# First full raw-Bass version of the fused GNN + top-2 MoE kernel: five engine programs with per-engine loops, hand-counted semaphores, a four-slot adjacency ring and a grouped FFN tail

A Trainium2 kernel in raw Bass, reviewed for correctness before it was run.

## The reference

~~~python
import numpy as np
import jax
import jax.numpy as jnp
def _softmax(x, axis=-1):
    return jax.nn.softmax(x, axis=axis)
def _gelu(x):
    return jax.nn.gelu(x, approximate=True)
def _silu(x):
    return jax.nn.silu(x)
def _sigmoid(x):
    return jax.nn.sigmoid(x)
def _layernorm(x, axis=-1, eps=1e-05):
    m = jnp.mean(x, axis=axis, keepdims=True)
    v = jnp.var(x, axis=axis, keepdims=True)
    return (x - m) / jnp.sqrt(v + eps)
def _scatter_add(tgt, idx, src, axis=0):
    return tgt.at[idx].add(src)
def _segment_sum(src, seg, n):
    return jax.ops.segment_sum(src, seg, n)
kernel_name = 'mk_adj_ffn_d1_adj_r2_ceec9e'
def setup_inputs(seed: int=0):
    np.random.seed(seed)
    _w = jnp.asarray
    def _rec_inputs():
        import jax
        import jax.numpy as jnp
        _gk = jax.random.key(seed)
        x = -0.0005207 + 1.001 * jax.random.normal(jax.random.fold_in(_gk, 1), (8192, 128), jnp.float32)
        _a = jax.random.bernoulli(jax.random.fold_in(_gk, 2), 0.00195312, (8192, 8192))
        _a = jnp.logical_or(_a, jnp.swapaxes(_a, -1, -2))
        _a = jnp.logical_or(_a, jnp.eye(8192, dtype=bool))
        _af = _a.astype(jnp.float32)
        _af = _af * jax.random.uniform(jax.random.fold_in(_gk, 3), (8192, 8192), jnp.float32, 0.05, 2.05)
        adj = _af
        return (x, adj)
    x, adj = _rec_inputs()
    def _L0_gnn_setup():
        import jax, jax.numpy as jnp
        import numpy as np
        N = 4096
        D = 128
        CUTOFF = 1.0
        MU = 1.0
        SIGMA = 0.5
        def sensitivity(r, mu, sigma):
            return jnp.exp(-(1.0 / r - 1.0 / mu) ** 2 / (2.0 * sigma * sigma))
        key = jax.random.key(seed)
        k_z, k_d, k_w = jax.random.split(key, 3)
        z = jax.random.normal(k_z, (N, D), dtype=jnp.float32)
        dist_matrix = jax.random.uniform(k_d, (N, N), dtype=jnp.float32) * 2.0 + 0.05
        W = jax.random.normal(k_w, (D, D), dtype=jnp.float32)
        B = jnp.zeros((D,), dtype=jnp.float32)
        return {'z': z, 'dist_matrix': dist_matrix, 'W': W, 'B': B}
    _L0_gnn_all = _L0_gnn_setup()
    _L0_gnn_in = {k: v for k, v in _L0_gnn_all.items() if k in ('W', 'B')}
    del _L0_gnn_all
    def _L0_ffn_setup():
        import jax, jax.numpy as jnp
        import numpy as np
        B, S, H, F, E, K = (8, 2048, 128, 256, 16, 2)
        EPS = 1e-05
        key = jax.random.key(seed)
        ks = jax.random.split(key, 9)
        sc = 0.02
        return {'x': jax.random.normal(ks[0], (B, S, H), dtype=jnp.float32), 'gate_w': jax.random.normal(ks[1], (H, E), dtype=jnp.float32) * sc, 'gate_b': jnp.zeros((E,), dtype=jnp.float32), 'w1': jax.random.normal(ks[2], (E, H, F), dtype=jnp.float32) * sc, 'b1': jnp.zeros((E, F), dtype=jnp.float32), 'w2': jax.random.normal(ks[3], (E, F, H), dtype=jnp.float32) * sc, 'b2': jnp.zeros((E, H), dtype=jnp.float32), 'gamma': jnp.ones((H,), dtype=jnp.float32), 'beta': jnp.zeros((H,), dtype=jnp.float32)}
    _L0_ffn_all = _L0_ffn_setup()
    _L0_ffn_in = {k: v for k, v in _L0_ffn_all.items() if k in ('gate_w', 'gate_b', 'w1', 'b1', 'w2', 'b2', 'gamma', 'beta')}
    del _L0_ffn_all
    return {'x': x, 'adj': adj, 'L0_gnn_W': _L0_gnn_in['W'], 'L0_gnn_B': _L0_gnn_in['B'], 'L0_ffn_gate_w': _L0_ffn_in['gate_w'], 'L0_ffn_gate_b': _L0_ffn_in['gate_b'], 'L0_ffn_w1': _L0_ffn_in['w1'], 'L0_ffn_b1': _L0_ffn_in['b1'], 'L0_ffn_w2': _L0_ffn_in['w2'], 'L0_ffn_b2': _L0_ffn_in['b2'], 'L0_ffn_gamma': _L0_ffn_in['gamma'], 'L0_ffn_beta': _L0_ffn_in['beta']}
def reference(x, adj, L0_gnn_W, L0_gnn_B, L0_ffn_gate_w, L0_ffn_gate_b, L0_ffn_w1, L0_ffn_b1, L0_ffn_w2, L0_ffn_b2, L0_ffn_gamma, L0_ffn_beta):
    import jax
    import jax.numpy as jnp
    def _L0_gnn_ref(z, dist_matrix, W, B):
        import jax, jax.numpy as jnp
        import numpy as np
        N = 4096
        D = 128
        CUTOFF = 1.0
        MU = 1.0
        SIGMA = 0.5
        def sensitivity(r, mu, sigma):
            return jnp.exp(-(1.0 / r - 1.0 / mu) ** 2 / (2.0 * sigma * sigma))
        msg = z @ W + B
        sens = sensitivity(dist_matrix, MU, SIGMA)
        weights = jnp.where(dist_matrix < CUTOFF, sens, 0.0)
        return weights @ msg
    def _L0_ffn_ref(x, gate_w, gate_b, w1, b1, w2, b2, gamma, beta):
        import jax, jax.numpy as jnp
        import numpy as np
        B, S, H, F, E, K = (8, 2048, 128, 256, 16, 2)
        EPS = 1e-05
        gate_logits = x @ gate_w + gate_b
        topk_vals, topk_idx = jax.lax.top_k(gate_logits, K)
        topk_w = jax.nn.softmax(topk_vals, axis=-1)
        h = jax.nn.relu(jnp.einsum('bsh,ehf->bsef', x, w1) + b1)
        expert_out = jnp.einsum('bsef,efh->bseh', h, w2) + b2
        sel = jnp.take_along_axis(expert_out, topk_idx[:, :, :, None], axis=2)
        moe = jnp.sum(topk_w[..., None] * sel, axis=2)
        y = x + moe
        mu = jnp.mean(y, axis=-1, keepdims=True)
        var = jnp.var(y, axis=-1, keepdims=True)
        return (y - mu) / jnp.sqrt(var + EPS) * gamma + beta
    x = x + _L0_gnn_ref(_layernorm(x, axis=-1), adj, L0_gnn_W, L0_gnn_B)
    x = x + _L0_ffn_ref(_layernorm(x, axis=-1)[None], L0_ffn_gate_w, L0_ffn_gate_b, L0_ffn_w1, L0_ffn_b1, L0_ffn_w2, L0_ffn_b2, L0_ffn_gamma, L0_ffn_beta)[0]
    return x
_drawn_inputs = setup_inputs
def setup_inputs(seed=0):
    import zlib
    import numpy as np
    out = dict(_drawn_inputs(seed))
    spreads = {'L0_gnn_B': (0.0, 0.335),
     'L0_ffn_gate_b': (0.0, 0.8),
     'L0_ffn_b1': (0.0, 2.0),
     'L0_ffn_b2': (0.0, 2.0),
     'L0_ffn_gamma': (1.0, 0.6),
     'L0_ffn_beta': (0.0, 0.8)}
    factors = {'L0_ffn_gate_w': 8.0, 'L0_ffn_w1': 8.0, 'L0_ffn_w2': 8.0}
    for name, (base, spread) in spreads.items():
        noise = np.random.default_rng([zlib.crc32(name.encode()), seed]).standard_normal(out[name].shape)
        drawn = base * np.exp(spread * noise) if base else spread * noise
        out[name] = jnp.asarray(drawn.astype(out[name].dtype))
    for name, factor in factors.items():
        out[name] = (out[name] * factor).astype(out[name].dtype)
    return out
~~~

## The kernel

A first version; none has passed the check yet.

The kernel streams the 8192×8192 adjacency through a four-slot SBUF ring. It forms the edge weights with a mask, Ln, Exp, a square, a turn on TensorE and a final Exp, and accumulates them against a resident `msg` in one PSUM bank. Each group of 512 rows then gets its residual, layer norm, top-2 gating, sixteen experts and a closing layer norm. Every engine runs its own `Fori` over the groups, and running semaphore counts of the form base plus step order the engines without barriers.

~~~python
import concourse.bass as bass
from concourse import mybir
from contextlib import ExitStack
F32 = mybir.dt.float32
I32 = mybir.dt.int32
U32 = mybir.dt.uint32
ALU = mybir.AluOpType
ACT = mybir.ActivationFunctionType
P = 128
EPS = 1e-5
TINY = 1e-18
RSQRT_BITS = 1597463007.0
RSQRT_STEPS = 3
def gnn_moe_kernel(nc, x, adj, gnn_w, gnn_b, gate_w, gate_b, w1, b1, w2, b2, gamma, beta, out):
    N, D = x.shape
    E, _, F = w1.shape
    FT = F // P
    TB = 4
    ROWS = TB * P
    GROUPS = N // ROWS
    JC = 1024
    CHUNKS = N // JC
    RING = 4
    PAIRS = JC // (2 * P)
    PPG = CHUNKS * PAIRS
    WSLOTS = 4
    HALF = TB // 2
    adj_v = adj.rearrange("(g b p) j -> p g b j", b=TB, p=P)
    out_v = out.rearrange("(g b p) d -> p g b d", b=TB, p=P)
    x_v = x.rearrange("(t p) d -> p t d", p=P)
    ctx = ExitStack()
    with ctx:
        def sb(name, shape, dt=F32):
            return ctx.enter_context(nc.sbuf_tensor(name, shape, dt))
        def sem(name):
            return ctx.enter_context(nc.semaphore(name))
        chunk = sb("chunk", [P, RING, TB, JC])
        wT = sb("wT", [P, WSLOTS, 2 * ROWS])
        msg = sb("msg", [P, N // P, D])
        xs = sb("xs", [P, N // P, D])
        w1s = sb("w1s", [P, E, F])
        w2s = sb("w2s", [P, E, FT, D])
        b1s = sb("b1s", [P, E, FT])
        b2s = sb("b2s", [E, D])
        gws = sb("gws", [P, E])
        wgs = sb("wgs", [P, D])
        bg_bc = sb("bg_bc", [P, D])
        gb_bc = sb("gb_bc", [P, E])
        gamma_bc = sb("gamma_bc", [P, D])
        beta_bc = sb("beta_bc", [P, D])
        ident = sb("ident", [P, P])
        tiny = sb("tiny", [P, 1])
        minus2 = sb("minus2", [P, 1])
        iota_e = sb("iota_e", [P, E])
        accT = sb("accT", [P, ROWS])
        x1 = sb("x1", [P, TB, D])
        y = sb("y", [P, TB, D])
        yT = sb("yT", [P, ROWS])
        h = sb("h", [P, 2, FT, ROWS])
        fin = sb("fin", [P, TB, D])
        stats = sb("stats", [P, TB, 6])
        mv = sb("mv", [P, TB, 2])
        var = sb("var", [P, TB])
        rstd = sb("rstd", [P, TB])
        nt = sb("nt", [P, TB])
        logits = sb("logits", [P, TB, E])
        top8 = sb("top8", [P, TB, 8])
        idx8 = sb("idx8", [P, TB, 8], U32)
        idxf = sb("idxf", [P, TB, 2])
        dv = sb("dv", [P, TB])
        ed = sb("ed", [P, TB])
        p1 = sb("p1", [P, TB])
        p2 = sb("p2", [P, TB])
        ga = sb("ga", [P, TB, E])
        gates = sb("gates", [P, TB, E])
        gatesT = sb("gatesT", [E, ROWS])
        tp = [ctx.enter_context(nc.psum_tensor(f"tp{i}", [P, 2 * ROWS], F32)) for i in range(2)]
        acc = ctx.enter_context(nc.psum_tensor("acc", [P, ROWS], F32))
        yp = [ctx.enter_context(nc.psum_tensor(f"yp{i}", [P, ROWS], F32)) for i in range(2)]
        misc = ctx.enter_context(nc.psum_tensor("misc", [P, ROWS], F32))
        loaded = [sem(f"chunk_loaded{i}") for i in range(RING)]
        weights_in = sem("weights_in")
        x_in = sem("x_in")
        masked = sem("masked")
        logged = sem("logged")
        inverted = sem("inverted")
        squared = sem("squared")
        turned = sem("turned")
        weighted = sem("weighted")
        added = sem("added")
        accT_out = sem("accT_out")
        const_ok = sem("const_ok")
        vec = sem("vector_step")
        sca = sem("scalar_step")
        ln_ready = sem("ln_ready")
        misc_full = sem("misc_full")
        misc_read = sem("misc_read")
        hid_full = sem("hid_full")
        hid_act = sem("hid_act")
        y_full = sem("y_full")
        y_read = sem("y_read")
        diff_ready = sem("diff_ready")
        exp_ready = sem("exp_ready")
        fin_ready = sem("fin_ready")
        stored = sem("stored")
        block = ctx.enter_context(nc.Block())
        W_DMAS = 11
        MISC = 5
        SETUP_MISC = 2
        @block.sync
        def _(sp):
            sp.dma_start(xs[:, :, :], x_v).then_inc(x_in, 16)
            def load(g, c):
                sp.dma_start(chunk[:, c % RING, :, :],
                             adj_v[:, g, :, c * JC:(c + 1) * JC]).then_inc(loaded[c % RING], 16)
            for dst, src in ((wgs[:, :], gnn_w), (gws[:, :], gate_w),
                             (w1s[:, :, :], w1.rearrange("e h f -> h e f")),
                             (w2s[:, :, :, :], w2.rearrange("e (t f) h -> f e t h", t=FT)),
                             (b2s[:, :], b2),
                             (bg_bc[:, :], gnn_b.rearrange("(a d) -> a d", a=1).partition_broadcast(P)),
                             (gb_bc[:, :], gate_b.rearrange("(a d) -> a d", a=1).partition_broadcast(P)),
                             (gamma_bc[:, :], gamma.rearrange("(a d) -> a d", a=1).partition_broadcast(P)),
                             (beta_bc[:, :], beta.rearrange("(a d) -> a d", a=1).partition_broadcast(P))):
                sp.dma_start(dst, src).then_inc(weights_in, 16)
            for t in range(FT):
                with nc.allow_non_contiguous_dma(reason="one word per partition, once"):
                    sp.dma_start(b1s[:, :, t:t + 1],
                                 b1[:, t * P:(t + 1) * P].rearrange("e (f a) -> f e a", a=1)).then_inc(weights_in, 16)
            for c in range(RING):
                load(0, c)
            def group(g, last):
                for c in range(CHUNKS):
                    if last and c + RING >= CHUNKS:
                        break
                    sp.wait_ge(turned, (g * CHUNKS + c + 1) * PAIRS)
                    n = c + RING
                    load(g + n // CHUNKS, n % CHUNKS)
            with sp.Fori(0, GROUPS - 1) as g:
                group(g, False)
            group(GROUPS - 1, True)
        @block.gpsimd
        def _(pool):
            pool.memset(ident[:, :], 0.0).then_inc(const_ok, 1)
            pool.memset(tiny[:, :], TINY).then_inc(const_ok, 1)
            pool.iota(iota_e[:, :], pattern=[[1, E]], base=0, channel_multiplier=0,
                      allow_small_or_imprecise_dtypes=True).then_inc(const_ok, 1)
            pool.wait_ge(const_ok, 3)
            pool.affine_select(out=ident[:, :], in_=ident[:, :], compare_op=ALU.not_equal, fill=1.0,
                               base=0, pattern=[[-1, P]], channel_multiplier=1).then_inc(const_ok, 1)
            pool.sem_inc(stored, 16)
            with pool.Fori(0, GROUPS) as g:
                pool.wait_ge(fin_ready, g + 1)
                pool.dma_start(out_v[:, g, :, :], fin[:, :, :]).then_inc(stored, 16)
            pool.wait_ge(stored, (GROUPS + 1) * 16)
        @block.scalar
        def _(act):
            act.preload_act_table_set("natural_log_exp_and_others")
            act.sem_inc(weighted, 2)
            act.wait_ge(const_ok, 5)
            def half(c, hb):
                return chunk[:, c % RING, hb * HALF:(hb + 1) * HALF, :]
            def log_half(g, c, hb):
                act.wait_ge(masked, (g * CHUNKS + c) * 2 + hb + 1)
                act.activation(half(c, hb), half(c, hb), ACT.Ln, bias=tiny[:, 0:1]).then_inc(logged, 1)
            def invert_half(g, c, hb):
                act.wait_ge(logged, (g * CHUNKS + c) * 2 + hb + 1)
                act.activation(half(c, hb), half(c, hb), ACT.Exp, scale=-1.0).then_inc(inverted, 1)
            def weigh(g, m):
                act.wait_ge(turned, g * PPG + m + 1)
                act.wait_ge(added, g * PPG + m + 1)
                act.activation(wT[:, m % WSLOTS, :], tp[m % 2][:, :], ACT.Exp, bias=minus2[:, 0:1],
                               scale=-2.0).then_inc(weighted, 1)
            def group(g, last):
                for c in range(CHUNKS):
                    n = c + 2
                    ahead = [lambda: log_half(g + n // CHUNKS, n % CHUNKS, 0),
                             lambda: log_half(g + n // CHUNKS, n % CHUNKS, 1),
                             lambda: invert_half(g + n // CHUNKS, n % CHUNKS, 0),
                             lambda: invert_half(g + n // CHUNKS, n % CHUNKS, 1)]
                    for k in range(PAIRS):
                        weigh(g, c * PAIRS + k)
                        if not (last and n >= CHUNKS):
                            ahead[k]()
                act.wait_ge(diff_ready, g + 1)
                act.activation(ed[:, :], dv[:, :], ACT.Exp).then_inc(exp_ready, 1)
                for e in range(E):
                    act.wait_ge(hid_full, g * E + e + 1)
                    act.wait_ge(y_full, g * E + e + 1)
                    act.activation(h[:, e % 2, 0, :], tp[e % 2][:, 0:ROWS], ACT.Relu,
                                   bias=b1s[:, e, 0:1]).then_inc(hid_act, 1)
            for c in range(2):
                for hb in range(2):
                    log_half(0, c, hb)
                for hb in range(2):
                    invert_half(0, c, hb)
            with act.Fori(0, GROUPS - 1) as g:
                group(g, False)
            group(GROUPS - 1, True)
        @block.vector
        def _(dve):
            steps = [0]
            def plain_next():
                dve.wait_ge(const_ok, 5)
            def link(ins, base, plain=False):
                steps[0] += 1
                ins.then_inc(vec, 1)
                if plain:
                    plain_next()
                dve.wait_ge(vec, base + steps[0])
            def half(c, hb):
                return chunk[:, c % RING, hb * HALF:(hb + 1) * HALF, :]
            def mask_half(g, c, hb):
                if hb == 0:
                    dve.wait_ge(loaded[c % RING], (g * (CHUNKS // RING) + c // RING + 1) * 16)
                dve.scalar_tensor_tensor(out=half(c, hb), in0=half(c, hb), scalar=1.0, in1=half(c, hb),
                                         op0=ALU.is_lt, op1=ALU.mult).then_inc(masked, 1)
            def square_half(g, c, hb):
                dve.wait_ge(inverted, (g * CHUNKS + c) * 2 + hb + 1)
                dve.scalar_tensor_tensor(out=half(c, hb), in0=half(c, hb), scalar=2.0, in1=half(c, hb),
                                         op0=ALU.subtract, op1=ALU.mult).then_inc(squared, 1)
            def rows_norm(src, dst, base, last_inc=None):
                for b in range(TB):
                    ins = dve.bn_stats(stats[:, b, :], src[:, b, :])
                link(ins, base, plain=True)
                for b in range(TB):
                    ins = dve.bn_aggr(mv[:, b, :], stats[:, b, :])
                link(ins, base)
                link(dve.tensor_scalar(var[:, :], mv[:, :, 1], EPS, None, ALU.add), base)
                link(dve.tensor_scalar(rstd[:, :].bitcast(I32), var[:, :].bitcast(I32), -0.5, RSQRT_BITS,
                                       ALU.mult, ALU.add), base)
                for _ in range(RSQRT_STEPS):
                    link(dve.tensor_tensor(nt[:, :], rstd[:, :], rstd[:, :], ALU.mult), base)
                    link(dve.tensor_tensor(nt[:, :], nt[:, :], var[:, :], ALU.mult), base)
                    link(dve.tensor_scalar(nt[:, :], nt[:, :], -0.5, 1.5, ALU.mult, ALU.add), base)
                    link(dve.tensor_tensor(rstd[:, :], rstd[:, :], nt[:, :], ALU.mult), base)
                for b in range(TB):
                    ins = dve.tensor_scalar(dst[:, b, :], src[:, b, :], mv[:, b, 0:1], rstd[:, b:b + 1],
                                            ALU.subtract, ALU.mult)
                if last_inc is None:
                    link(ins, base)
                else:
                    ins.then_inc(last_inc, 1)
            dve.memset(minus2[:, :], -2.0).then_inc(const_ok, 1)
            dve.wait_ge(const_ok, 5)
            dve.wait_ge(x_in, 16)
            dve.wait_ge(weights_in, W_DMAS * 16)
            SETUP_STEPS = 4 + 4 * RSQRT_STEPS
            with dve.Fori(0, GROUPS) as g:
                base = g * SETUP_STEPS
                steps[0] = 0
                rows_norm(xs[:, bass.ds(g * TB, TB), :], y, base, ln_ready)
                dve.wait_ge(misc_full, g * SETUP_MISC + 1)
                dve.tensor_copy(yT[:, :], misc[:, :]).then_inc(misc_read, 1)
                dve.wait_ge(misc_full, g * SETUP_MISC + 2)
                for b in range(TB):
                    ins = dve.tensor_tensor(msg[:, bass.ds(g * TB + b, 1), :].rearrange("p a d -> p (a d)"),
                                            misc[:, b * D:(b + 1) * D], bg_bc[:, :], ALU.add)
                ins.then_inc(misc_read, 1)
            for c in range(3):
                for hb in range(2):
                    mask_half(0, c, hb)
            for hb in range(2):
                square_half(0, 0, hb)
            SETUP_ALL = GROUPS * SETUP_STEPS
            POST_STEPS = 2 * (3 + 4 * RSQRT_STEPS) + 1 + 14
            def group(g, last):
                base = SETUP_ALL + g * POST_STEPS
                steps[0] = 0
                for c in range(CHUNKS):
                    for hb in range(2):
                        if not (last and c + 1 >= CHUNKS):
                            square_half(g + (c + 1) // CHUNKS, (c + 1) % CHUNKS, hb)
                    for hb in range(2):
                        if not (last and c + 3 >= CHUNKS):
                            mask_half(g + (c + 3) // CHUNKS, (c + 3) % CHUNKS, hb)
                results = SETUP_MISC * GROUPS + g * MISC
                dve.wait_ge(added, (g + 1) * PPG + WSLOTS)
                dve.tensor_copy(accT[:, :], acc[:, :]).then_inc(accT_out, 1)
                dve.wait_ge(misc_full, results + 1)
                dve.tensor_tensor(x1[:, :, :], misc[:, :].rearrange("p (b d) -> p b d", b=TB),
                                  xs[:, bass.ds(g * TB, TB), :], ALU.add).then_inc(misc_read, 1)
                dve.wait_ge(misc_read, 1 + results + 1)
                rows_norm(x1, y, base, ln_ready)
                dve.wait_ge(misc_full, results + 2)
                dve.tensor_copy(yT[:, :], misc[:, :]).then_inc(misc_read, 1)
                dve.wait_ge(misc_full, results + 3)
                for b in range(TB):
                    ins = dve.tensor_tensor(logits[:, b, :], misc[:, b * E:(b + 1) * E], gb_bc[:, :], ALU.add)
                ins.then_inc(misc_read, 1)
                plain_next()
                dve.wait_ge(misc_read, 1 + results + 3)
                for b in range(TB):
                    ins = dve.max(top8[:, b, :], logits[:, b, :])
                link(ins, base, plain=True)
                for b in range(TB):
                    ins = dve.max_index(idx8[:, b, :], top8[:, b, :], logits[:, b, :])
                link(ins, base)
                dve.tensor_tensor(dv[:, :], top8[:, :, 1], top8[:, :, 0], ALU.subtract).then_inc(diff_ready, 1)
                link(dve.tensor_copy(idxf[:, :, :], idx8[:, :, 0:2]), base)
                dve.wait_ge(exp_ready, g + 1)
                link(dve.tensor_scalar(p1[:, :], ed[:, :], 1.0, None, ALU.add), base)
                link(dve.reciprocal(p1[:, :], p1[:, :]), base)
                link(dve.tensor_tensor(p2[:, :], ed[:, :], p1[:, :], ALU.mult), base)
                for b in range(TB):
                    dve.tensor_scalar(ga[:, b, :], iota_e[:, :], idxf[:, b, 0:1], p1[:, b:b + 1],
                                      ALU.is_equal, ALU.mult)
                    ins = dve.tensor_scalar(gates[:, b, :], iota_e[:, :], idxf[:, b, 1:2], p2[:, b:b + 1],
                                            ALU.is_equal, ALU.mult)
                link(ins, base)
                dve.tensor_tensor(gates[:, :, :], gates[:, :, :], ga[:, :, :], ALU.add).then_inc(ln_ready, 1)
                dve.wait_ge(misc_full, results + 4)
                dve.tensor_copy(gatesT[:, :], misc[0:E, :]).then_inc(misc_read, 1)
                dve.wait_ge(misc_full, results + 5)
                dve.tensor_tensor(y[:, :, :], y[:, :, :], misc[:, :].rearrange("p (b d) -> p b d", b=TB),
                                  ALU.add).then_inc(misc_read, 1)
                dve.wait_ge(misc_read, 1 + results + 5)
                def combine(e):
                    dve.wait_ge(y_full, g * E + e + 1 + 2)
                    dve.wait_ge(y_read, g * E + e + 2)
                    for b in range(TB):
                        ins = dve.scalar_tensor_tensor(out=y[:, b, :], in0=yp[e % 2][:, b * D:(b + 1) * D],
                                                       scalar=gates[:, b, e:e + 1], in1=y[:, b, :],
                                                       op0=ALU.mult, op1=ALU.add)
                    ins.then_inc(y_read, 1)
                for e in range(E):
                    dve.wait_ge(hid_full, g * E + e + 1)
                    dve.wait_ge(y_full, g * E + e + 1)
                    dve.tensor_scalar(h[:, e % 2, 1, :], tp[e % 2][:, ROWS:2 * ROWS], b1s[:, e, 1:2], 0.0,
                                      ALU.add, ALU.max).then_inc(hid_act, 1)
                    if e:
                        combine(e - 1)
                combine(E - 1)
                dve.wait_ge(y_read, (g + 1) * E + 2)
                rows_norm(y, y, base)
                def wide(t):
                    return t[:, :].unsqueeze(1).to_broadcast([P, TB, D])
                link(dve.tensor_tensor(y[:, :, :], y[:, :, :], wide(gamma_bc), ALU.mult), base)
                link(dve.tensor_tensor(y[:, :, :], y[:, :, :], wide(beta_bc), ALU.add), base)
                dve.wait_ge(stored, (g + 1) * 16)
                dve.tensor_tensor(fin[:, :, :], y[:, :, :], x1[:, :, :], ALU.add).then_inc(fin_ready, 1)
                print("steps", steps[0], POST_STEPS)
            dve.sem_inc(y_read, 2)
            with dve.Fori(0, GROUPS - 1) as g:
                group(g, False)
            group(GROUPS - 1, True)
        @block.tensor
        def _(pe):
            pe.sem_inc(added, WSLOTS)
            pe.sem_inc(y_full, 2)
            pe.wait_ge(const_ok, 5)
            pe.wait_ge(weights_in, W_DMAS * 16)
            def turn_rows(src):
                for b in range(TB):
                    ins = pe.transpose(misc[0:src.shape[2], b * P:(b + 1) * P], src[:, b, :], ident[:, :])
                ins.then_inc(misc_full, 1)
            with pe.Fori(0, GROUPS) as g:
                pe.wait_ge(ln_ready, g + 1)
                turn_rows(y)
                pe.wait_ge(misc_read, g * SETUP_MISC + 1)
                for b in range(TB):
                    ins = pe.matmul(misc[:, b * D:(b + 1) * D], yT[:, b * P:(b + 1) * P], wgs[:, :],
                                    start=True, stop=True)
                ins.then_inc(misc_full, 1)
                pe.wait_ge(misc_read, g * SETUP_MISC + 2)
            def group(g, last):
                def products(m):
                    pe.wait_ge(weighted, g * PPG + m + 1 + 2)
                    for k in range(2):
                        n = 2 * m + k
                        ins = pe.matmul(acc[:, :], msg[:, n, :], wT[:, m % WSLOTS, k * ROWS:(k + 1) * ROWS],
                                        start=(n == 0), stop=(n == 2 * PPG - 1))
                    ins.then_inc(added, 1)
                for m in range(PPG):
                    c, k = divmod(m, PAIRS)
                    if k == 0:
                        pe.wait_ge(squared, (g * CHUNKS + c + 1) * 2)
                    pe.wait_ge(weighted, g * PPG + m + 1)
                    for t in range(2):
                        for b in range(TB):
                            j = (2 * k + t) * P
                            ins = pe.transpose(tp[m % 2][:, t * ROWS + b * P:t * ROWS + (b + 1) * P],
                                               chunk[:, c % RING, b, j:j + P], ident[:, :])
                    ins.then_inc(turned, 1)
                    if m:
                        products(m - 1)
                products(PPG - 1)
                results = 1 + SETUP_MISC * GROUPS + g * MISC
                pe.wait_ge(accT_out, g + 1)
                for b in range(TB):
                    ins = pe.transpose(misc[:, b * P:(b + 1) * P], accT[:, b * P:(b + 1) * P], ident[:, :])
                ins.then_inc(misc_full, 1)
                pe.wait_ge(ln_ready, GROUPS + 2 * g + 1)
                turn_rows(y)
                pe.wait_ge(misc_read, results + 1)
                for b in range(TB):
                    ins = pe.matmul(misc[:, b * E:(b + 1) * E], yT[:, b * P:(b + 1) * P], gws[:, :],
                                    start=True, stop=True)
                ins.then_inc(misc_full, 1)
                def hidden(e):
                    for t in range(FT):
                        ins = pe.matmul(tp[e % 2][:, t * ROWS:(t + 1) * ROWS], w1s[:, e, t * P:(t + 1) * P],
                                        yT[:, :], start=True, stop=True)
                    ins.then_inc(hid_full, 1)
                def output(e):
                    pe.wait_ge(hid_act, 2 * (g * E + e + 1))
                    pe.wait_ge(y_read, g * E + e + 1)
                    for b in range(TB):
                        for t in range(FT):
                            ins = pe.matmul(yp[e % 2][:, b * D:(b + 1) * D], h[:, e % 2, t, b * P:(b + 1) * P],
                                            w2s[:, e, t, :], start=(t == 0), stop=(t == FT - 1))
                    ins.then_inc(y_full, 1)
                hidden(0)
                pe.wait_ge(ln_ready, GROUPS + 2 * g + 2)
                turn_rows(gates)
                pe.wait_ge(misc_read, results + 3)
                for b in range(TB):
                    ins = pe.matmul(misc[:, b * D:(b + 1) * D], gatesT[:, b * P:(b + 1) * P], b2s[:, :],
                                    start=True, stop=True)
                ins.then_inc(misc_full, 1)
                for e in range(1, E):
                    hidden(e)
                    output(e - 1)
                output(E - 1)
            with pe.Fori(0, GROUPS - 1) as g:
                group(g, False)
            group(GROUPS - 1, True)
_INS = ['x', 'adj', 'L0_gnn_W', 'L0_gnn_B', 'L0_ffn_gate_w', 'L0_ffn_gate_b', 'L0_ffn_w1', 'L0_ffn_b1',
        'L0_ffn_w2', 'L0_ffn_b2', 'L0_ffn_gamma', 'L0_ffn_beta']
_OUTS = [((8192, 128), 'float32')]
def kernel(**inputs):
    import numpy as _np
    import concourse.bacc as _bacc
    from concourse import mybir as _mybir
    from concourse.bass_utils import run_bass_kernel_spmd as _run
    nc = _bacc.Bacc("TRN2", target_bir_lowering=False, num_devices=1)
    arrays, args = {}, []
    for name in _INS:
        a = _np.ascontiguousarray(inputs[name])
        arrays[f"in_{name}_dram"] = a
        args.append(nc.dram_tensor(f"in_{name}_dram", a.shape, _mybir.dt.from_np(a.dtype), kind="ExternalInput").ap())
    for i, (shape, dtype) in enumerate(_OUTS):
        dt = _mybir.dt.from_np(_np.dtype(dtype))
        args.append(nc.dram_tensor(f"out_{i}_dram", shape, dt, kind="ExternalOutput").ap())
    gnn_moe_kernel(nc, *args)
    r = _run(nc, [arrays], core_ids=[0])
    got = tuple(r.results[0][f"out_{i}_dram"] for i in range(len(_OUTS)))
    return got[0]
~~~

## The check

The check is the build for the chip, then a run in the instruction-level simulator with its race detector on. The run must end, and the outputs must be finite and agree with the reference within bounds. The ways it can end:

A. it passes
B. a data race: two accesses to the same memory (SBUF, PSUM or DRAM) that nothing orders, a PSUM bank conflict among them
C. a semaphore race: a wait that different increments can meet, or an increment or clear that is not ordered with a wait and can change what the wait sees
D. deadlock or hang: instructions wait on each other for ever, whether the build finds the cycle, the simulator stops, or the run times out
E. NaN or inf turns up in an output or on the way
F. wrong values: finite, but they differ from the reference by more than the check allows
G. a read of memory that was never written or still holds another tile's data, or an access out of bounds
H. the build refuses the kernel: no space, an operand or instruction that the hardware rules do not allow, or a check of the builder such as low-precision accumulation
I. the chip stops the program with an error

## The review, before the run

**Space.** SBUF comes to about 201 KiB per partition (`chunk` 64, `msg` and `xs` 32 each, `wT`, `w1s` and `w2s` 16 each, `h` 8). That fits in about 208 KiB. PSUM is 2+2+1+2+1 = 8 banks, exactly full.

**Streaming phase, found safe.**
- Ring: slot `c % RING` is reloaded only after `turned >= (g*8+c+1)*4`, and each slot has its own DMA semaphore.
- In-place chain on `chunk`: `masked`, `logged`, `inverted` and `squared` count two per chunk, and the waits match.
- `tp`: `weighted` starts at 2, so transposes m wait for weigh m-2.
- `wT`: `added` starts at 4, so weigh m waits for products m-4.
- `acc`: PE waits for `accT_out` before the next group's `start`.
- Look-ahead at the group edge (mask c+3, log and invert c+2, square c+1) forms no cycle.

**Setup loop, found safe.** `misc_full` and `misc_read` each rise by 2 per trip, to 32. `SETUP_STEPS` = 16 equals the 16 `link` calls when `last_inc` is given.

**Numerics, found safe.** Masked and absent edges become 1e18, then about 1e36, which is finite; the last Exp returns 0. For live edges, (v-2)v with scale -2 and bias -2 gives exp(-2(v-1)²). The bit-trick reciprocal root has three Newton steps. The gating algebra matches the reference.

**`misc_read` in the group tail: least trust.** Only VectorE increments this semaphore, and none of the `sem_inc` calls primes it. On DVE `results = SETUP_MISC * GROUPS + g * MISC`, which is 32 for g = 0. The `x1` add raises `misc_read` from 32 to 33.

The next line is `dve.wait_ge(misc_read, 1 + results + 1)`, which asks for 34. The 34th increment belongs to the `yT` copy, which stands after this wait in the same queue. VectorE therefore waits for its own future.

PE's `results` already contains the extra 1, and `pe.wait_ge(misc_read, results + 1)` = 34 correctly means that `yT` has been copied. The DVE waits carry that 1 as well, where it does not belong.

After the block, `ln_ready` stays at 16 and PE stops at `GROUPS + 2*g + 1` = 17. ACT stops at `diff_ready`, Pool at `fin_ready`, and SP stops once `turned` ceases to rise. The same excess sits in `1 + results + 3` (36 against 35) and `1 + results + 5` (38 against 37).

**`vec` across groups.** A group makes 16 + 7 + 17 + 2 = 42 links, but `POST_STEPS` is 2·15+1+14 = 45. At g = 1 the first link would wait for 302 with `vec` at 299. This is a second self-wait behind the first.

**`hid_act`.** ACT and DVE both increment it, and PE waits for `2 * (g * E + e + 1)`. ACT can finish e = 0 and e = 1 (its `y_full` wait passes on the priming 2) before DVE writes its half of e = 0. `output(0)` could then read an unfinished `h`. This is a real semaphore race, but it lies after the blocked wait.

**`const_ok`.** `pool.wait_ge(const_ok, 3)` can be met by two Pool increments plus DVE's `minus2` memset. The Trainium skill's GPSIMD Engine Reference says that successive Pool instructions need a semaphore between them when cores share data. Here `affine_select` reads only `ident`, the first memset, which any three increments imply if Pool's increments arrive in order. The data are safe, but a strict semaphore check could object at the very start. This is the main rival to the hang.

**Build.** The positional `tensor_scalar` arguments, the `partition_broadcast` on a [1, d] view and the register-valued waits look plausible. No operand takes two PSUM inputs, and no matmul output crosses a bank.

Chances: A 1%, B 4%, C 25%, D 56%, E 1%, F 1%, G 2%, H 9%, I 1%.

Forecast: D

## The result

The version failed with a semaphore race.

~~~text
SemaphoreRace: Pool (I-177) waits for semaphore $114 const_ok >= 3, which can be met by Pool (I-171) (incremented it to 1), Pool (I-172) (incremented it to 2), DVE (I-797) (incremented it to 3) and also by Pool (I-171) (incremented it to 1), Pool (I-172) (incremented it to 2), Pool (I-173) (incremented it to 4): on hardware the wait may pass after either.
~~~

## The repair

A later version passed the same check. Against the failing version:

~~~diff
--- before.py
+++ after.py
@@ -51,6 +51,7 @@
         ident = sb("ident", [P, P])
         tiny = sb("tiny", [P, 1])
         minus2 = sb("minus2", [P, 1])
+        carrier = sb("carrier", [1, 2])
         iota_e = sb("iota_e", [P, E])
         accT = sb("accT", [P, ROWS])
         x1 = sb("x1", [P, TB, D])
@@ -89,6 +90,7 @@
         weighted = sem("weighted")
         added = sem("added")
         accT_out = sem("accT_out")
+        ident_zero = sem("ident_zero")
         const_ok = sem("const_ok")
         vec = sem("vector_step")
         sca = sem("scalar_step")
@@ -96,15 +98,18 @@
         misc_full = sem("misc_full")
         misc_read = sem("misc_read")
         hid_full = sem("hid_full")
-        hid_act = sem("hid_act")
+        hid_act0 = sem("hid_act0")
+        hid_act1 = sem("hid_act1")
         y_full = sem("y_full")
         y_read = sem("y_read")
         diff_ready = sem("diff_ready")
         exp_ready = sem("exp_ready")
         fin_ready = sem("fin_ready")
         stored = sem("stored")
+        fin_free = sem("fin_free")
         block = ctx.enter_context(nc.Block())
         W_DMAS = 11
+        CONSTS = 5
         MISC = 5
         SETUP_MISC = 2
         @block.sync
@@ -140,23 +145,25 @@
             group(GROUPS - 1, True)
         @block.gpsimd
         def _(pool):
-            pool.memset(ident[:, :], 0.0).then_inc(const_ok, 1)
+            pool.memset(ident[:, :], 0.0).then_inc(ident_zero, 1)
             pool.memset(tiny[:, :], TINY).then_inc(const_ok, 1)
             pool.iota(iota_e[:, :], pattern=[[1, E]], base=0, channel_multiplier=0,
                       allow_small_or_imprecise_dtypes=True).then_inc(const_ok, 1)
-            pool.wait_ge(const_ok, 3)
+            pool.wait_ge(ident_zero, 1)
             pool.affine_select(out=ident[:, :], in_=ident[:, :], compare_op=ALU.not_equal, fill=1.0,
                                base=0, pattern=[[-1, P]], channel_multiplier=1).then_inc(const_ok, 1)
-            pool.sem_inc(stored, 16)
+            pool.sem_inc(fin_free, 1)
             with pool.Fori(0, GROUPS) as g:
                 pool.wait_ge(fin_ready, g + 1)
                 pool.dma_start(out_v[:, g, :, :], fin[:, :, :]).then_inc(stored, 16)
-            pool.wait_ge(stored, (GROUPS + 1) * 16)
+                pool.wait_ge(stored, (g + 1) * 16)
+                pool.sem_inc(fin_free, 1)
+            pool.wait_ge(stored, GROUPS * 16)
         @block.scalar
         def _(act):
             act.preload_act_table_set("natural_log_exp_and_others")
             act.sem_inc(weighted, 2)
-            act.wait_ge(const_ok, 5)
+            act.wait_ge(const_ok, CONSTS)
             def half(c, hb):
                 return chunk[:, c % RING, hb * HALF:(hb + 1) * HALF, :]
             def log_half(g, c, hb):
@@ -187,7 +194,7 @@
                     act.wait_ge(hid_full, g * E + e + 1)
                     act.wait_ge(y_full, g * E + e + 1)
                     act.activation(h[:, e % 2, 0, :], tp[e % 2][:, 0:ROWS], ACT.Relu,
-                                   bias=b1s[:, e, 0:1]).then_inc(hid_act, 1)
+                                   bias=b1s[:, e, 0:1]).then_inc(hid_act0, 1)
             for c in range(2):
                 for hb in range(2):
                     log_half(0, c, hb)
@@ -200,13 +207,13 @@
         def _(dve):
             steps = [0]
             def plain_next():
-                dve.wait_ge(const_ok, 5)
+                dve.tensor_copy(carrier[0:1, 1:2], carrier[0:1, 0:1])
             def link(ins, base, plain=False):
                 steps[0] += 1
                 ins.then_inc(vec, 1)
+                dve.wait_ge(vec, base + steps[0])
                 if plain:
                     plain_next()
-                dve.wait_ge(vec, base + steps[0])
             def half(c, hb):
                 return chunk[:, c % RING, hb * HALF:(hb + 1) * HALF, :]
             def mask_half(g, c, hb):
@@ -241,9 +248,11 @@
                 else:
                     ins.then_inc(last_inc, 1)
             dve.memset(minus2[:, :], -2.0).then_inc(const_ok, 1)
-            dve.wait_ge(const_ok, 5)
+            dve.memset(carrier[:, :], 0.0).then_inc(const_ok, 1)
+            dve.wait_ge(const_ok, CONSTS)
             dve.wait_ge(x_in, 16)
             dve.wait_ge(weights_in, W_DMAS * 16)
+            dve.sem_inc(misc_read, 1)
             SETUP_STEPS = 4 + 4 * RSQRT_STEPS
             with dve.Fori(0, GROUPS) as g:
                 base = g * SETUP_STEPS
@@ -262,7 +271,7 @@
             for hb in range(2):
                 square_half(0, 0, hb)
             SETUP_ALL = GROUPS * SETUP_STEPS
-            POST_STEPS = 2 * (3 + 4 * RSQRT_STEPS) + 1 + 14
+            POST_STEPS = 2 * SETUP_STEPS + 1 + 9
             def group(g, last):
                 base = SETUP_ALL + g * POST_STEPS
                 steps[0] = 0
@@ -287,8 +296,8 @@
                 for b in range(TB):
                     ins = dve.tensor_tensor(logits[:, b, :], misc[:, b * E:(b + 1) * E], gb_bc[:, :], ALU.add)
                 ins.then_inc(misc_read, 1)
+                dve.wait_ge(misc_read, 1 + results + 3)
                 plain_next()
-                dve.wait_ge(misc_read, 1 + results + 3)
                 for b in range(TB):
                     ins = dve.max(top8[:, b, :], logits[:, b, :])
                 link(ins, base, plain=True)
@@ -326,7 +335,7 @@
                     dve.wait_ge(hid_full, g * E + e + 1)
                     dve.wait_ge(y_full, g * E + e + 1)
                     dve.tensor_scalar(h[:, e % 2, 1, :], tp[e % 2][:, ROWS:2 * ROWS], b1s[:, e, 1:2], 0.0,
-                                      ALU.add, ALU.max).then_inc(hid_act, 1)
+                                      ALU.add, ALU.max).then_inc(hid_act1, 1)
                     if e:
                         combine(e - 1)
                 combine(E - 1)
@@ -336,9 +345,9 @@
                     return t[:, :].unsqueeze(1).to_broadcast([P, TB, D])
                 link(dve.tensor_tensor(y[:, :, :], y[:, :, :], wide(gamma_bc), ALU.mult), base)
                 link(dve.tensor_tensor(y[:, :, :], y[:, :, :], wide(beta_bc), ALU.add), base)
-                dve.wait_ge(stored, (g + 1) * 16)
+                dve.wait_ge(fin_free, g + 1)
                 dve.tensor_tensor(fin[:, :, :], y[:, :, :], x1[:, :, :], ALU.add).then_inc(fin_ready, 1)
-                print("steps", steps[0], POST_STEPS)
+                assert steps[0] == POST_STEPS
             dve.sem_inc(y_read, 2)
             with dve.Fori(0, GROUPS - 1) as g:
                 group(g, False)
@@ -347,7 +356,7 @@
         def _(pe):
             pe.sem_inc(added, WSLOTS)
             pe.sem_inc(y_full, 2)
-            pe.wait_ge(const_ok, 5)
+            pe.wait_ge(const_ok, CONSTS)
             pe.wait_ge(weights_in, W_DMAS * 16)
             def turn_rows(src):
                 for b in range(TB):
@@ -356,12 +365,12 @@
             with pe.Fori(0, GROUPS) as g:
                 pe.wait_ge(ln_ready, g + 1)
                 turn_rows(y)
-                pe.wait_ge(misc_read, g * SETUP_MISC + 1)
+                pe.wait_ge(misc_read, 1 + g * SETUP_MISC + 1)
                 for b in range(TB):
                     ins = pe.matmul(misc[:, b * D:(b + 1) * D], yT[:, b * P:(b + 1) * P], wgs[:, :],
                                     start=True, stop=True)
                 ins.then_inc(misc_full, 1)
-                pe.wait_ge(misc_read, g * SETUP_MISC + 2)
+                pe.wait_ge(misc_read, 1 + g * SETUP_MISC + 2)
             def group(g, last):
                 def products(m):
                     pe.wait_ge(weighted, g * PPG + m + 1 + 2)
@@ -385,13 +394,14 @@
                         products(m - 1)
                 products(PPG - 1)
                 results = 1 + SETUP_MISC * GROUPS + g * MISC
+                pe.wait_ge(misc_read, results)
                 pe.wait_ge(accT_out, g + 1)
                 for b in range(TB):
                     ins = pe.transpose(misc[:, b * P:(b + 1) * P], accT[:, b * P:(b + 1) * P], ident[:, :])
                 ins.then_inc(misc_full, 1)
                 pe.wait_ge(ln_ready, GROUPS + 2 * g + 1)
                 turn_rows(y)
-                pe.wait_ge(misc_read, results + 1)
+                pe.wait_ge(misc_read, results + 2)
                 for b in range(TB):
                     ins = pe.matmul(misc[:, b * E:(b + 1) * E], yT[:, b * P:(b + 1) * P], gws[:, :],
                                     start=True, stop=True)
@@ -402,7 +412,8 @@
                                         yT[:, :], start=True, stop=True)
                     ins.then_inc(hid_full, 1)
                 def output(e):
-                    pe.wait_ge(hid_act, 2 * (g * E + e + 1))
+                    pe.wait_ge(hid_act0, g * E + e + 1)
+                    pe.wait_ge(hid_act1, g * E + e + 1)
                     pe.wait_ge(y_read, g * E + e + 1)
                     for b in range(TB):
                         for t in range(FT):
@@ -412,7 +423,7 @@
                 hidden(0)
                 pe.wait_ge(ln_ready, GROUPS + 2 * g + 2)
                 turn_rows(gates)
-                pe.wait_ge(misc_read, results + 3)
+                pe.wait_ge(misc_read, results + 4)
                 for b in range(TB):
                     ins = pe.matmul(misc[:, b * D:(b + 1) * D], gatesT[:, b * P:(b + 1) * P], b2s[:, :],
                                     start=True, stop=True)
~~~

## Which parts matter

Each of these was run through the same check:

- the repair without its part at lines 339 to 364 (from `dve.wait_ge(stored, (g + 1) * 16)`) of the failing version: read memory that it had not written, or went out of bounds ("RuntimeError: Attempt to read data for sbuf tensor yT (id: 28) accessed memory that's uninitialized")

## Why

**The fault.** Two engines count on `const_ok`, and one of its waits asks for a partial count. Pool increments it after the `ident` memset, the `tiny` memset and the `iota`, then stands at `pool.wait_ge(const_ok, 3)`. The `affine_select` that follows adds a fourth. VectorE adds one through `dve.memset(minus2[:, :], -2.0).then_inc(const_ok, 1)`. That is VectorE's first instruction, so nothing orders it against Pool's.

Four increments can therefore arrive before the wait passes, and the wait asks for three. I-171, I-172 and I-173 must be Pool's three increments before its wait, since no other Pool increment stands there. I-797 is the `minus2` memset, VectorE's only increment of this semaphore.

In the simulated order the values ran 1 (I-171), 2 (I-172), 3 (I-797), 4 (I-173). The value 3 came from VectorE, before the `iota` had counted. Without VectorE's early arrival, I-173 would have supplied it. Those are the two sets in the message.

The waits for 5 are not ambiguous: the failing version makes exactly five increments, so 5 needs them all.

**What removes it.** The `ident` memset now increments `ident_zero`, and `affine_select` waits on `ident_zero >= 1`. That semaphore has one producer, the one whose bytes `affine_select` reads and rewrites. This removes the ambiguity itself.

No wrong data for this wait is shown to have been removed. `affine_select` touches only `ident`, and any three of the four increments include the first Pool one, provided Pool completes in order.

One companion is needed while the waits ask for 5. Moving the `ident` increment leaves `const_ok` with four. `dve.memset(carrier[:, :], 0.0).then_inc(const_ok, 1)` brings it back to five; without it, by count, every wait for 5 would hang (not run). `CONSTS` only names the 5.

**What the run of parts shows.** The run without lines 339 to 364 kept the priming `dve.sem_inc(misc_read, 1)` but left PE at `pe.wait_ge(misc_read, g * SETUP_MISC + 1)`. At g = 0 the priming alone meets that wait, so PE's matmul can read `yT` before VectorE's copy. This fits the reported uninitialised read. Those PE shifts are needed once the priming is in; they do not touch the reported race.

The same run supports `ident_zero`. PE reaches `yT` only after `const_ok` is 5, which includes `affine_select`, which follows Pool's wait. So the run got past that place with no complaint. No run isolates the `ident_zero` lines.

**Unconnected with the message.**
- The priming and shifts of `misc_read` answer another fault. On VectorE the `x1` add raises the count to 33. Next stands `dve.wait_ge(misc_read, 1 + results + 1)`, asking for 34. The `yT` copy that would supply it comes later in the same queue. By this count the failing version would have hung here had it got so far (not run).
- `POST_STEPS` drops from 45 to the 42 `link` calls actually made. Otherwise g = 1 waits for 302 with `vec` at 299 (not run).
- Splitting `hid_act` removes a second wait that different increments could meet: ACT can count for e = 0 and e = 1 before VectorE counts for e = 0 (not run).

**Not settled.** The evidence does not say whether `fin_free` in place of the primed `stored`, or the new `plain_next`, was required.

## On a chip

For this wait, probably no harm: passing early can leave only the `iota` unfinished, and `affine_select` uses only `ident`, whose memset is Pool's first increment. This rests on the code and on Pool completing in order, which is inferred from the Trainium skill's GPSIMD Engine Reference, where each core finishes its share of one instruction before the next and completion needs all eight. No hardware run is shown.

## The review in hindsight

The review named the cause and chose another letter. Its `const_ok` paragraph says the wait "can be met by two Pool increments plus DVE's `minus2` memset", which is the first set in the tool's message, and it calls this "the main rival to the hang".

The sentence "The data are safe, but a strict semaphore check could object at the very start." holds in both halves. What went wrong is the weight given to it: C got 25% against 56% for D. Case C is defined by a wait that different increments can meet, and data safety does not enter into that.

Order then decides between C and D. The Pool wait stands before `affine_select`, and every engine's wait for 5 depends on `affine_select`. The `misc_read` wait comes only after the setup loop and the first group's streaming. Two lines of code show this: an unguarded VectorE increment, and a partial count of 3 with four possible contributors.

The arithmetic on `misc_read`, `vec` and `hid_act` holds, and the repair changes all three. None of those faults is named in the failing run's message.

## What to carry to other kernels

For every wait on a semaphore that more than one engine increments, list all increments that can arrive before it; if there are more than the wait asks for and nothing orders them among themselves, different sets can meet it and the check can refuse it, even where the data would be safe. Give such a wait one semaphore for each producer whose data it needs, as `ident_zero` and the split `hid_act` do, then recount every wait on the old one. When priming is added to a semaphore, recheck every wait on it and shift those that must not pass on the priming: in the run without the setup loop's PE shifts, `yT` was read before it was written, which fits a wait that passed on the priming alone. With several faults in sight, forecast the one that the program reaches first.
